# A change to a kernel

A Trainium2 kernel in raw Bass. Each change is traced through the code before it is run; then its result is given, and at the end why.

## The inputs

From the reference program:

~~~python
kernel_name = 'mk_lm_tower_d1_tok_ids1024_r4_4b7766'
~~~

The reference program's inputs, by name, type and shape:

~~~text
x: int32 [2, 2048]
L0_tok_emb_table: float32 [50257, 256]
L0_attn_Wqkv: float32 [256, 768]
L0_attn_bqkv: float32 [768]
L0_attn_Wout: float32 [256, 256]
L0_attn_bout: float32 [256]
L0_ffn_Wg: float32 [256, 8]
L0_ffn_bg: float32 [8]
L0_ffn_W1: float32 [8, 256, 1024]
L0_ffn_b1: float32 [8, 1024]
L0_ffn_W2: float32 [8, 1024, 256]
L0_ffn_b2: float32 [8, 256]
~~~

## The kernel

This version passes the check below. Parts that the changes do not touch are left out, as marked.

~~~python
from contextlib import ExitStack
import concourse.bass as bass
from concourse import mybir
F32 = mybir.dt.float32
F16 = mybir.dt.float16
BF16 = mybir.dt.bfloat16
I32 = mybir.dt.int32
U32 = mybir.dt.uint32
ALU = mybir.AluOpType
ACT = mybir.ActivationFunctionType
AX_X = mybir.AxisListType.X
P = 128
B, S, D = 2, 2048, 256
TOKENS = B * S
TILES = TOKENS // P
NB = S // P
DC = D // P
H, DH = 16, 16
PAIRS = H // 2
VW = DH + 1
E, F = 8, 1024
FC = F // P
TOPK = 2
GROUP = 4
GROUPS = TILES // GROUP
GT = GROUP * P
BLOCKS = B * (NB + 2)
PADDED = BLOCKS * P
REGION = TOKENS + P
SLOTS = TOPK * TOKENS // P + E - 1
SLOTS_RUN = SLOTS + SLOTS % 2
# ... lines 32 to 35 left out
HS = 16.0
YS = HS * WS
# ... lines 38 to 56 stand in the diff
        def sem(name):
            return top.enter_context(nc.semaphore(name))
        psum = top.enter_context(nc.psum_tensor("psum", [P, 8, 512], F32))
        psum16 = psum[:].bitcast(F16)
        w1_16 = keep("w1_16", [P, E * DC * 2 * F], F16)
        w2_16 = keep("w2_16", [P, E * FC * 2 * D], F16)
        b1_col = keep("b1_col", [P, E * FC], F32)
        wo16 = keep("wo16", [P, DC, 2, D], F16)
        wg16 = keep("wg16", [P, DC, 2, E], F16)
        bias3 = keep("bias3", [3, D + E], BF16)
        ones3 = keep("ones3", [3, P], BF16)
        ident16 = keep("ident16", [P, P], F16)
        ident32 = keep("ident32", [P, P], F32)
        before = keep("before", [P, P], BF16)
        ones_sq = keep("ones_sq", [P, P], BF16)
# ... lines 72 to 80 stand in the diff
            def sb(name, shape, dt):
                return ph.enter_context(nc.sbuf_tensor(name, shape, dt))
            idx_all = sb("idx_all", [P, TILES], I32)
            idx_col = sb("idx_col", [P, 2, GROUP], I32)
            h_t = sb("h_t", [P, 2, GROUP, D], F32)
            pe_xs = sb("pe_xs", [P, 2, GROUP, D], F32)
            x16 = sb("x16", [P, GROUP, 2, D], F16)
# ... lines 88 to 104 left out
            s_small = sem("small_loaded")
# ... lines 106 to 111 left out
            s_idx = sem("index_column_copied")
# ... lines 113 to 118 left out
            s_tr = sem("x_transposed")
# ... lines 120 to 155 left out
            def _(sp):
# ... lines 157 to 161 left out
                def load_weights(e, rows):
                    for r in rows:
# ... lines 164 to 167 left out
                        else:
                            src = w2[bass.ds(e * F + (r - 2) * 4 * P, 4 * P), :].rearrange("(c p) n -> p c n", p=P)
# ... lines 170 to 175 left out
                def step(i, r):
# ... lines 177 to 181 left out
                    for m in range(4):
                        sp.wait_ge(s_qk_lo, g * 4 + m + 1)
                        for part in range(3):
                            lo = (part == 2) if m < 2 else (part == 1)
                            if m < 2:
                                dst = q_stack[m % 2, part * P:(part + 1) * P, bass.ds(g * GT, GT)]
                            else:
                                dst = k_stack[m % 2, part * P:(part + 1) * P, bass.ds(g * GT + P + (g // (NB // GROUP)) * 2 * P, GT)]
# ... lines 190 to 201 left out
                sp.dma_start(own_weights[2][1], wout.rearrange("(c p) n -> p c n", p=P)).then_inc(s_w_in[2], 16)
                sp.dma_start(own_weights[3][1], wg.rearrange("(c p) n -> p c n", p=P)).then_inc(s_w_in[3], 16)
# ... lines 204 to 215 stand in the diff
                    for u in range(GROUP):
                        sp.wait_ge(s_h_out[r][u], GROUPS // 2 * 16)
            @block.gpsimd
            def _(pool):
                g_ = nc.gpsimd
                def gather(i, r, u):
                    t = (i * 2 + r) * GROUP + u
                    wait(pool, s_emb[r][u], i * 16)
                    g_.tensor_copy(idx_col[:, r, u:u + 1], idx_all[:, bass.ds(t, 1)]).then_inc(s_idx, 1)
# ... lines 225 to 365 left out
            def _(pe):
                def transpose(i, r):
                    g = i * 2 + r
                    wait(pe, s_xT, g * 2)
                    for u in range(GROUP):
                        pe.wait_ge(s_lo, g * GROUP + u + 1)
                        for c in range(2 * DC):
                            at = ((u % 2) * 4 + c) * P
                            last = nc.tensor.transpose(psum16[:, u // 2, at:at + P],
                                                       x16[:, u, c // DC, (c % DC) * P:(c % DC + 1) * P], ident16[:])
                        if u % 2:
                            last.then_inc(s_tr, 1)
# ... lines 378 to 403 left out
                transpose(0, 0)
# ... lines 405 to 433 stand in the diff
        self.k_stack = k_stack
        self.mask_tab = mask_tab
        self.minus_half = minus_half
        self.nc = nc
        self.ones3 = ones3
# ... lines 439 to 462 stand in the diff
        nonlocal n
        if last:
            ins.then_inc(done, 1)
            return
        ins.then_inc(step, 1)
        n += 1
        dve.wait_ge(step, n)
# ... lines 470 to 474 left out
    then(v_.scalar_tensor_tensor(out=out3, in0=tmp, scalar=sel[:, 1:2], in1=out3, op0=ALU.mult, op1=ALU.add))
    then(v_.tensor_tensor(row, row, tmp, ALU.subtract))
    then(v_.tensor_copy(tmp, row))
    then(v_.scalar_tensor_tensor(out=out3, in0=tmp, scalar=sel[:, 2:3], in1=out3, op0=ALU.mult, op1=ALU.add), last=True)
def held(eng, s_passed, *waits):
    for sem, v in waits:
        wait(eng, sem, v)
    eng.sem_inc(s_passed, 1)
def wait(eng, semaphore, value):
    if not isinstance(value, int) or value > 0:
        eng.wait_ge(semaphore, value)
def turns(eng, count, turn):
    turn(0)
    with eng.Fori(1, count) as i:
        turn(i)
ROUTE_STEPS = 16
def attend(k):
    nc, sem, psum, psum16 = k.nc, k.sem, k.psum, k.psum16
    ident16, ident32, bias3, ones3 = k.ident16, k.ident32, k.bias3, k.ones3
    with ExitStack() as ph:
        def sb(name, shape, dt):
            return ph.enter_context(nc.sbuf_tensor(name, shape, dt))
        RING = 4
# ... lines 498 to 501 left out
        hh = sb("hh", [P, 2, D], F32)
# ... lines 503 to 509 left out
        a16 = sb("a16", [P, 2, D], F16)
        stat = sb("stat2", [P, 6], F32)
# ... lines 512 to 518 stand in the diff
        gi = sb("gi", [P, 8], U32)
        member = sb("member", [P, E], BF16)
        pos_t = sb("pos_t", [P, RING, TOPK], I32)
# ... lines 522 to 533 left out
        s_h2 = sem("h2_added")
        s_h2o = sem("h2_stored")
        s_ln = sem("ln2_steps")
        s_var, s_rstd = sem("ln2_variance"), sem("ln2_inv_std")
        s_xhi, s_xlo = sem("x2_hi"), sem("x2_lo")
        s_xtr, s_x2T, s_gate = sem("x2_transposed"), sem("x2T_copied"), sem("gate_logits")
        s_gm, s_ge = sem("gate_max_negated"), sem("gate_exp")
        s_rt = sem("route_steps")
# ... lines 542 to 547 stand in the diff
        def over_tiles(eng, step, peeled=1):
# ... lines 549 to 560 left out
        def _(sp):
# ... lines 562 to 577 left out
            def load_values(i, u):
# ... lines 579 to 582 left out
                sp.dma_start(vs[:, r, :, :, :].rearrange("p j h w -> p j (h w)"),
                             k.v_rows[bass.ds(at, 3 * P), :].rearrange("(j p) n -> p j n", p=P)).then_inc(s_vl[r], 16)
            def load_residual(i, u):
                t = i * RING + u
                r = u % 2
                wait(sp, s_h2o, (t - 1) * 16)
                sp.dma_start(hh[:, r, :], k.h1_rows[bass.ds(t * P, P), :]).then_inc(s_h1[r], 16)
# ... lines 590 to 593 left out
                             mT[:]).then_inc(s_mrow[u], 16)
# ... lines 595 to 601 stand in the diff
                if known(t, 3):
                    load(*ahead(i, u, 3))
                    load_mask(*ahead(i, u, 3))
# ... lines 605 to 619 left out
            sp.wait_ge(s_h2o, TILES * 16)
        @block.gpsimd
        def _(pool):
            g_ = nc.gpsimd
            g_.memset(ks[:].rearrange("p r q t -> p (r q t)").bitcast(F32), 0.0).then_inc(s_zero, 1)
            def inv_std(t):
# ... lines 626 to 632 stand in the diff
            def body(i, u, t):
                for p in range(PAIRS):
                    held(pool, k.s_passed, (s_exp, t * PAIRS + p + 1))
                    pr = probs[:, p % 4, :, :, :]
                    g_.affine_select(out=pr[:, 0, :, :], in_=pr[:, 0, :, :], compare_op=ALU.is_ge, fill=0.0, base=0,
                                     pattern=[[0, 2], [-1, P]], channel_multiplier=1).then_inc(s_sel, 1)
                    g_.affine_select(out=pr[:, 2, :, :], in_=pr[:, 2, :, :], compare_op=ALU.is_ge, fill=0.0, base=0,
                                     pattern=[[0, 2], [1, P]], channel_multiplier=-1).then_inc(s_sel, 1)
                    if p == 2 and known(t, -2):
                        inv_std(t - 2)
                    if p in (4, 6) and known(t, -4):
                        scatter(*ahead(i, u, -4), t - 4, (p // 2 - 2,))
            over_tiles(pool, body)
            last = TILES // RING - 1
            inv_std(TILES - 2)
            scatter(last, 0, TILES - 4)
            inv_std(TILES - 1)
            for u in range(1, RING):
                scatter(last, u, TILES - RING + u)
            for u in range(RING):
                pool.wait_ge(s_sc1[u], TILES // RING * TOPK * 16)
        @block.scalar
        def _(act):
            a_ = nc.scalar
            def out_copy(t):
                wait(act, s_pv, t * PAIRS + PAIRS)
                wait(act, s_alo, t)
                a_.copy(oT[:], psum[:, 6, :]).then_inc(s_oT, 1)
            def att_hi(t):
                wait(act, s_att, t + 1)
                wait(act, s_atr, t)
                a_.copy(a16[:, 0, :], att).then_inc(s_ahi, 1)
            def x_hi(i, u, t):
                wait(act, s_ln, t * 3 + 3)
                wait(act, s_sc1[u], i * TOPK * 16)
                a_.copy(x16[:, u, 0:D], xs2[:]).then_inc(s_xhi, 1)
            def att_copy(t):
                wait(act, s_atr, t + 1)
                a_.copy(actT[:].rearrange("p c t -> p (c t)"), psum16[:, 7, 0:4 * P]).then_inc(s_aT, 1)
            def x_copy(t):
                wait(act, s_xtr, t + 1)
                a_.copy(actT[:].rearrange("p c t -> p (c t)"), psum16[:, 7, 0:4 * P]).then_inc(s_x2T, 1)
            def gate_exp(t):
                wait(act, s_gm, t + 1)
                wait(act, s_rt, t * ROUTE_STEPS)
                a_.activation(g8[:, 1, :], psum[:, 7, 0:E], ACT.Exp, bias=gs[:, 0:1], scale=1.0 / PS,
                              accum_out=gs[:, 1:2]).then_inc(s_ge, 1)
# ... lines 680 to 711 left out
        def _(dve):
# ... lines 713 to 745 left out
            def statistics(u, t, n):
                if n == 0:
                    wait(dve, s_h2, t + 1)
                    v_.bn_stats(stat[:], hh[:, u % 2, :]).then_inc(s_ln, 1)
# ... lines 750 to 752 left out
                if n == 2:
                    wait(dve, s_ln, t * 3 + 2)
                    v_.tensor_scalar(rstd[:, 0:1], mv[:, 1:2], EPS, XS ** -2, ALU.add, ALU.mult).then_inc(s_var, 1)
            def norm2(u, t):
                wait(dve, s_rstd, t + 1)
                wait(dve, s_xlo, t)
                v_.tensor_scalar(xs2[:], hh[:, u % 2, :], mv[:, 0:1], rstd[:, 1:2], ALU.subtract, ALU.mult).then_inc(s_ln, 1)
            def x_lo(u, t):
                wait(dve, s_xhi, t + 1)
                v_.tensor_tensor(x16[:, u, D:2 * D], xs2[:], x16[:, u, 0:D], ALU.subtract).then_inc(s_xlo, 1)
            def gate_max(t):
                held(dve, k.s_passed, (s_gate, t + 1))
                v_.max(g8[:, 0, :], psum[:, 7, 0:E]).then_inc(s_rt, 1)
# ... lines 766 to 772 stand in the diff
                    wait(dve, s_ge, t + 1)
                    v_.reciprocal(gs[:, 2:3], gs[:, 1:2]).then_inc(s_rt, 1)
                if n == 1:
                    made(0)
                    v_.tensor_scalar(g8[:, 2, :], g8[:, 1, :], gs[:, 2:3], None, ALU.mult).then_inc(s_rt, 1)
                if n == 2:
                    held(dve, k.s_passed, (s_rt, t * ROUTE_STEPS + 2 + 1))
                    v_.max(g8[:, 3, :], g8[:, 2, :]).then_inc(s_rt, 1)
# ... lines 781 to 787 left out
                if n == 5:
                    made(3)
                    v_.tensor_copy(g8[:, 4, :], gi[:]).then_inc(s_rt, 1)
                if n == 6:
                    made(4)
                    v_.reciprocal(gs[:, 4:5], gs[:, 3:4]).then_inc(s_rt, 1)
                if n == 7:
                    made(5)
                    v_.tensor_scalar(g8[:, 5, :], k.iota_e[:], g8[:, 4, 0:1], None, ALU.is_equal).then_inc(s_rt, 1)
                if n == 8:
                    made(5)
# ... lines 799 to 813 stand in the diff
                    wait(dve, s_pos, t)
                    v_.tensor_tensor(g8[:, 7, :], psum[:, 7, 16:16 + E], k.base[:, r, :], ALU.add).then_inc(s_rt, 1)
                if n == 1:
                    v_.tensor_tensor(k.base[:, 1 - r, :], psum[:, 7, 16 + E:16 + 2 * E], k.base[:, r, :], ALU.add).then_inc(s_rt, 1)
                if n in (2, 3):
                    made(0)
                    c = n - 2
# ... lines 821 to 829 stand in the diff
            for t in range(2):
# ... lines 831 to 834 left out
            def step(i, u, t):
# ... lines 836 to 838 left out
                for s in range(H):
                    if known(t, 2):
                        maxima(*ahead(i, u, 2), t + 2, s)
                    if known(t, -2):
                        at = ahead(i, u, -2)
                        if s == 1:
                            residual(*at, t - 2)
# ... lines 846 to 852 stand in the diff
                            norm2(at[1], t - 2)
                        if s == 12:
                            x_lo(at[1], t - 2)
                    if known(t, -3):
                        if s == 8:
# ... lines 858 to 872 stand in the diff
                residual(last, u, t)
# ... lines 874 to 885 stand in the diff
            x_lo(RING - 2, TILES - 2)
# ... lines 887 to 898 left out
        def _(pe):
# ... lines 900 to 949 left out
            def project(t):
                wait(pe, s_aT, t + 1)
                three_pass(psum[:, 7, 0:D], actT, k.wo16, ones3[:, 0:P], bias3[:, KEPT_OUT:KEPT_OUT + D]).then_inc(s_wo, 1)
# ... lines 953 to 959 stand in the diff
            def gate(t):
                wait(pe, s_x2T, t + 1)
                three_pass(psum[:, 7, 0:E], actT, k.wg16, ones3[:, 0:P], bias3[:, KEPT_G:KEPT_G + E]).then_inc(s_gate, 1)
            def projection_read(t):
                wait(pe, s_h2, min(t + 1, TILES) if isinstance(t, int) else t + 1)
            def rank(t):
# ... lines 966 to 968 left out
                nc.tensor.matmul(psum[:, 7, 16 + E:16 + 2 * E], k.ones_sq[:], member[:], start=True, stop=True).then_inc(s_rank, 1)
# ... lines 970 to 1014 left out
            for u in (RING - 2, RING - 1):
# ... lines 1016 to 1022 stand in the diff
    def then(ins):
        ins.then_inc(s_step, 1)
        step[0] += 1
        dve.wait_ge(s_step, step[0])
# ... lines 1027 to 1035 stand in the diff
    then(v_.tensor_copy(si[:, 0, :], up))
    then(v_.tensor_scalar(si[:, 1, :], si[:, 0, :], P.bit_length() - 1, None, ALU.arith_shift_right))
    then(v_.tensor_copy(tiles, si[:, 1, :]))
# ... lines 1039 to 1061 stand in the diff
        def sb(name, shape, dt):
# ... lines 1063 to 1092 stand in the diff
    nc, sem, psum, psum16 = k.nc, k.sem, k.psum, k.psum16
# ... lines 1094 to 1100 stand in the diff
        y = sb("y", [P, 2, D], F32)
        b2_all = sb("b2_all", [P, E * D], F32)
        s_b2 = sem("b2_loaded")
        s_x = [sem(f"rows_loaded{u}") for u in range(2)]
        s_tr = [sem(f"rows_transposed{u}") for u in range(2)]
        s_xT = [sem(f"rows_T_copied{u}") for u in range(2)]
        s_h = [sem(f"hidden_made{u}") for u in range(2)]
# ... lines 1108 to 1115 stand in the diff
            return eng.value_load(k.slot_tab[0:1, which, bass.ds(s, 1)], min_val=0, max_val=top)
        @block.sync
        def _(sp):
            sp.dma_start(b2_all[:], k.b2.to_broadcast([P, E * D])).then_inc(s_b2, 16)
# ... lines 1120 to 1134 stand in the diff
        @block.scalar
        def _(act):
            def turn(i):
                for u in range(2):
                    e = entry(act, 0, i * 2 + u)
                    wait(act, s_lo[u], i * 2)
                    for f in range(FC):
                        wait(act, s_h[u], i * 2 + f // 4 + 1)
                        nc.scalar.activation(gel[:, u, f, :], psum[:, 2 + 2 * u + f // 4, (f % 4) * P:(f % 4 + 1) * P],
                                             ACT.Gelu_apprx_tanh, bias=k.b1_col[:, bass.ds(e * FC + f, 1)],
                                             scale=1.0 / PS).then_inc(s_g[u], 1)
            turns(act, SLOTS_RUN // 2, turn)
        @block.vector
        def _(dve):
            v_ = nc.vector
            def y_copy(i, u):
                dve.wait_ge(s_y[u], i + 1)
# ... lines 1152 to 1158 stand in the diff
                    dve.wait_ge(s_g[u], i * FC + half * 4 + 4)
                    if half == 0:
                        wait(dve, s_y[u], i)
                    v_.tensor_scalar(h16[:, u, 0, c, :], gel[:, u, c, :], HS, None, ALU.mult).then_inc(s_hi[u], 1)
                    dve.wait_ge(s_hi[u], i * 2 + half + 1)
                    v_.scalar_tensor_tensor(out=h16[:, u, 1, c, :], in0=gel[:, u, c, :], scalar=HS, in1=h16[:, u, 0, c, :],
                                            op0=ALU.mult, op1=ALU.subtract).then_inc(s_lo[u], 1)
            def x_copy(i, u):
                dve.wait_ge(s_tr[u], i + 1)
                wait(dve, s_h[u], i * 2)
                v_.tensor_copy(xT[:, u, :, :].rearrange("p c t -> p (c t)"), psum16[:, u, 0:4 * P]).then_inc(s_xT[u], 1)
            dve.wait_ge(s_b2, 16)
            x_copy(0, 0)
            def step(i, u, first, last):
# ... lines 1173 to 1178 stand in the diff
            step(0, 1, False, False)
            with dve.Fori(1, SLOTS_RUN // 2 - 1) as i:
                step(i, 0, False, False)
                step(i, 1, False, False)
            step(SLOTS_RUN // 2 - 1, 0, False, False)
            step(SLOTS_RUN // 2 - 1, 1, False, True)
            y_copy(SLOTS_RUN // 2 - 1, 1)
        @block.tensor
        def _(pe):
            def transpose(i, u):
                pe.wait_ge(s_x[u], (i + 1) * 16)
                wait(pe, s_xT[u], i)
                for c in range(2 * DC):
                    last = nc.tensor.transpose(psum16[:, u, c * P:(c + 1) * P], xin[:, u, c * P:(c + 1) * P], k.ident16[:])
                last.then_inc(s_tr[u], 1)
            def hidden(i, u, e):
                pe.wait_ge(s_xT[u], i + 1)
                wait(pe, s_g[u], i * FC)
                for f in range(FC):
                    ps = psum[:, 2 + 2 * u + f // 4, (f % 4) * P:(f % 4 + 1) * P]
# ... lines 1199 to 1224 left out
            with pe.Fori(1, SLOTS_RUN // 2 - 1) as i:
                step(i, 0, False, False)
                step(i, 1, False, False)
# ... lines 1228 to 1295 stand in the diff
    inv = np.power(10000.0, (np.float32(-2.0) * i / np.float32(D)).astype(np.float64)).astype(np.float32)
    ang = pos[:, None] * inv[None, :]
    table = np.stack([np.sin(ang.astype(np.float64)), np.cos(ang.astype(np.float64))], axis=-1)
    return np.tile(table.reshape(S, D).astype(np.float32), (B, 1))
def window_masks(np):
# ... lines 1301 to 1305 left out
    return np.tile(np.where(inside, 0, NEG_BITS).reshape(NB * P, 3 * P).astype(np.uint16), (B, 1))
def kernel(x, L0_tok_emb_table, L0_attn_Wqkv, L0_attn_bqkv, L0_attn_Wout, L0_attn_bout, L0_ffn_Wg, L0_ffn_bg,
# ... lines 1308 to 1317 left out
    row = np.concatenate([lay(bqkv)[0], np.asarray(L0_attn_bout), np.asarray(L0_ffn_bg)])
# ... lines 1319 to 1321 left out
    arrays = {
# ... lines 1323 to 1333 left out
        "part_sel": np.eye(3, dtype=np.float32),
        "mask_tab": window_masks(np),
        "valid_row": np.tile(valid.reshape(1, 1, -1), (1, PAIRS, 1)),
        "iota8": np.tile(np.arange(E, dtype=np.float32), (P, 1)),
# ... lines 1338 to 1348 stand in the diff
~~~

## The check

Each version is built for the chip and then run in the instruction-level simulator with its race detector on. The run must end, and the outputs must be finite and agree with the reference within bounds. A version can fail by a data race, a semaphore race, a deadlock, NaN or inf, wrong values, a read of memory that it has not written, or a refusal by the build. The simulator fills memory that was never written with NaN and refuses most reads of bytes that still belong to an earlier tile. The race detector takes semaphore waits and drains, with what follows from them, as order. Queue order serves between TensorE's matmuls and transposes, except in the row-tile case below; on another engine it does not order a compute instruction's write after an earlier compute instruction's read, whatever the distance. It also counts as data races, when nothing orders them, two engines on one PSUM bank and 32-partition quadrant, reads included; two matmuls from different row tiles of one tiling mode into one bank and quadrant; and two Pool instructions in which different Q7 cores both read or both write the same 16 partitions, the cores being counted from each operand's start partition. A wait on an engine's compute instruction covers its earlier compute instructions. Most reads of SBUF or PSUM bytes last written under another tensor's name are refused, padding included.

## Change 1, to the kernel above

~~~diff
--- before.py
+++ after.py
@@ -38,19 +38,18 @@
 SCALE = 1.0 / D ** 0.5
 NEG_BITS = 0xF149
 ONES_ROW = 112
+XW = 2 * D + 8
 OB_QKV, OB_OUT, OB_G, OB_2 = 0, 3 * D, 4 * D, 4 * D + E
 KEPT_OUT, KEPT_G = 0, D
 WROWS = 4
 def build(nc, x_idx, emb, pe_tab, wqkv, wout, wg, w1, b1, w2, b2, biases, part_sel,
-          mask_tab, valid_row, iota8, slot_iota, region_base, part_col, out):
+          mask_tab, valid_row, iota8, slot_iota, region_base, part_col, token_of, out):
     dram = lambda n, s, d: nc.dram_tensor(n, s, d, kind="Internal").ap()
     q_stack = dram("q_stack", (2, 3 * P, TOKENS), F16)
     k_stack = dram("k_stack", (2, 3 * P, PADDED), F16)
     v_rows = dram("v_rows", (PADDED, H * VW), F32)
     h1_rows = dram("h1_rows", (TOKENS, D), F32)
-    h2_rows = dram("h2_rows", (TOKENS, D), F32)
-    x_lists = dram("x_lists", (E * REGION, 2 * D), F16)
-    y_slots = dram("y_slots", (SLOTS_RUN * P, D), F32)
+    x_lists = dram("x_lists", (E * REGION, XW), F16)
     with ExitStack() as top:
         def keep(name, shape, dt):
             return top.enter_context(nc.sbuf_tensor(name, shape, dt))
@@ -72,9 +71,8 @@
         minus_half = keep("minus_half", [P, 1], F32)
         iota_e = keep("iota_e", [P, E], F32)
         base = keep("base", [P, 2, E], F32)
-        pos_all = keep("pos_all", [P, TILES * TOPK], F32)
-        y_pos = keep("y_pos", [P, TILES * TOPK], I32)
-        w_all = keep("w_all", [P, TILES * TOPK], F32)
+        token_no = keep("token_no", [P, TILES], I32)
+        slot_expert = keep("slot_expert", [P, SLOTS_RUN], F32)
         slot_tab = keep("slot_tab", [1, 2, SLOTS_RUN], I32)
         s_passed = sem("waits_passed")
         with ExitStack() as ph:
@@ -204,12 +202,13 @@
                 sp.dma_start(sel[:], part_sel).then_inc(s_bias_in, 16)
                 sp.dma_start(brow[:], biases).then_inc(s_bias_in, 16)
                 load_positions(0, 1)
-                for dst, src in ((iota_e[:], iota8), (base[:, 0, :], region_base), (b1_col[:], b1)):
+                for dst, src in ((iota_e[:], iota8), (base[:, 0, :], region_base), (b1_col[:], b1),
+                                 (token_no[:], token_of)):
                     sp.dma_start(dst, src).then_inc(s_small, 16)
                 store_h(0, 0)
                 load_weights(0, range(WROWS))
                 group_turns(sp, step)
-                sp.wait_ge(s_small, 3 * 16)
+                sp.wait_ge(s_small, 4 * 16)
                 sp.wait_ge(s_qk_out, GROUPS * 12 * 16)
                 sp.wait_ge(s_v_out, GROUPS * 16)
                 for r in two:
@@ -405,29 +404,27 @@
                 pe.wait_ge(s_w_lo, WROWS)
                 pe.wait_ge(s_bias, 2)
                 group_turns(pe, step)
-        shared = Shared(b1_col=b1_col, b2=b2, base=base, before=before, bias3=bias3,
-                        h1_rows=h1_rows, h2_rows=h2_rows, ident16=ident16, ident32=ident32, iota_e=iota_e,
-                        k_stack=k_stack, mask_tab=mask_tab, minus_half=minus_half, nc=nc, ones3=ones3,
-                        ones_sq=ones_sq, out=out, part_col=part_col, pos_all=pos_all, psum=psum,
-                        psum16=psum16, q_stack=q_stack, s_passed=s_passed, sem=sem, slot_iota=slot_iota,
-                        slot_tab=slot_tab, v_rows=v_rows, valid_row=valid_row, w1_16=w1_16, w2_16=w2_16,
-                        w_all=w_all, wg16=wg16, wo16=wo16, x_lists=x_lists, y_pos=y_pos, y_slots=y_slots)
+        shared = Shared(b1_col=b1_col, b2=b2, base=base, before=before, bias3=bias3, h1_rows=h1_rows,
+                        ident16=ident16, ident32=ident32, iota_e=iota_e, k_stack=k_stack, mask_tab=mask_tab,
+                        minus_half=minus_half, nc=nc, ones3=ones3, ones_sq=ones_sq, out=out,
+                        part_col=part_col, psum=psum, psum16=psum16, q_stack=q_stack, s_passed=s_passed,
+                        sem=sem, slot_expert=slot_expert, slot_iota=slot_iota, slot_tab=slot_tab,
+                        token_no=token_no, v_rows=v_rows, valid_row=valid_row, w1_16=w1_16, w2_16=w2_16,
+                        wg16=wg16, wo16=wo16, x_lists=x_lists)
         attend(shared)
         plan(shared)
         experts(shared)
-        combine(shared)
 class Shared:
-    def __init__(self, b1_col, b2, base, before, bias3, h1_rows, h2_rows, ident16, ident32, iota_e,
-                 k_stack, mask_tab, minus_half, nc, ones3, ones_sq, out, part_col, pos_all, psum, psum16,
-                 q_stack, s_passed, sem, slot_iota, slot_tab, v_rows, valid_row, w1_16, w2_16, w_all, wg16,
-                 wo16, x_lists, y_pos, y_slots):
+    def __init__(self, b1_col, b2, base, before, bias3, h1_rows, ident16, ident32, iota_e, k_stack, mask_tab,
+                 minus_half, nc, ones3, ones_sq, out, part_col, psum, psum16, q_stack, s_passed, sem,
+                 slot_expert, slot_iota, slot_tab, token_no, v_rows, valid_row, w1_16, w2_16, wg16, wo16,
+                 x_lists):
         self.b1_col = b1_col
         self.b2 = b2
         self.base = base
         self.before = before
         self.bias3 = bias3
         self.h1_rows = h1_rows
-        self.h2_rows = h2_rows
         self.ident16 = ident16
         self.ident32 = ident32
         self.iota_e = iota_e
@@ -439,24 +436,22 @@
         self.ones_sq = ones_sq
         self.out = out
         self.part_col = part_col
-        self.pos_all = pos_all
         self.psum = psum
         self.psum16 = psum16
         self.q_stack = q_stack
         self.s_passed = s_passed
         self.sem = sem
+        self.slot_expert = slot_expert
         self.slot_iota = slot_iota
         self.slot_tab = slot_tab
+        self.token_no = token_no
         self.v_rows = v_rows
         self.valid_row = valid_row
         self.w1_16 = w1_16
         self.w2_16 = w2_16
-        self.w_all = w_all
         self.wg16 = wg16
         self.wo16 = wo16
         self.x_lists = x_lists
-        self.y_pos = y_pos
-        self.y_slots = y_slots
 def split_bias(dve, v_, row, tmp, out3, scale, sel, step, done):
     n = 0
     def then(ins, last=False):
@@ -512,7 +507,7 @@
         mv = sb("mv2", [P, 2], F32)
         rstd = sb("rstd2", [P, 2], F32)
         xs2 = sb("xs2", [P, D], F32)
-        x16 = sb("x16_2", [P, RING, 2 * D], F16)
+        x16 = sb("x16_2", [P, RING, XW], F16)
         actT = sb("actT", [P, 2 * DC, P], F16)
         g8 = sb("g8", [P, 12, E], F32)
         gs = sb("gs", [P, 8], F32)
@@ -542,6 +537,7 @@
         s_mem, s_rank, s_pos = sem("members_marked"), sem("ranks_made"), sem("positions_made")
         s_sc1 = [sem(f"rows_scattered{u}") for u in range(RING)]
         s_po = sem("output_bank_zeroed")
+        s_tok = sem("token_number_copied")
         block = ph.enter_context(nc.Block())
         def ahead(i, u, n):
             return i + (u + n) // RING, (u + n) % RING
@@ -595,7 +591,7 @@
             def store(i, u):
                 t = i * RING + u
                 wait(sp, s_ln, t * 3 + 3)
-                sp.dma_start(k.h2_rows[bass.ds(t * P, P), :], hh[:, u % 2, :]).then_inc(s_h2o, 16)
+                sp.dma_start(k.out[bass.ds(t * P, P), :], hh[:, u % 2, :]).then_inc(s_h2o, 16)
             def body(i, u, t):
                 if known(t, 1):
                     max_row(*ahead(i, u, 1))
@@ -626,7 +622,10 @@
                 wait(pool, s_var, t + 1)
                 g_.tensor_tensor(rstd[:, 1:2], rstd[:, 0:1], k.minus_half[:], ALU.pow).then_inc(s_rstd, 1)
             def scatter(i, u, t, experts=(0, 1)):
-                held(pool, k.s_passed, (s_pos, t + 1))
+                wait(pool, s_pos, t + 1)
+                if 0 in experts:
+                    g_.tensor_copy(x16[:, u, 2 * D:2 * D + 2].bitcast(I32), k.token_no[:, bass.ds(t, 1)]).then_inc(s_tok, 1)
+                held(pool, k.s_passed, (s_tok, t + 1))
                 for c in experts:
                     g_.indirect_dma_start(k.x_lists, bass.IndirectOffsetOnAxis(pos_t[:, u, c:c + 1], 0), x16[:, u, :], None)\
                       .then_inc(s_sc1[u], 16)
@@ -766,7 +765,7 @@
                 wait(dve, s_rt, t * ROUTE_STEPS + 1)
                 wait(dve, s_ge, t)
                 v_.tensor_scalar(gs[:, 0:1], g8[:, 0, 0:1], -1.0 / PS, None, ALU.mult).then_inc(s_gm, 1)
-            def route(t, n):
+            def route(u, t, n):
                 def made(m):
                     wait(dve, s_rt, t * ROUTE_STEPS + 2 + m)
                 if n == 0:
@@ -799,15 +798,17 @@
                     v_.tensor_scalar(g8[:, 6, :], k.iota_e[:], g8[:, 4, 1:2], None, ALU.is_equal).then_inc(s_rt, 1)
                 if n == 9:
                     made(6)
-                    v_.tensor_scalar(k.w_all[:, bass.ds(t * TOPK, TOPK)], g8[:, 3, 0:TOPK], gs[:, 4:5], None,
+                    v_.tensor_scalar(x16[:, u, 2 * D + 2:2 * D + 6].bitcast(F32), g8[:, 3, 0:TOPK], gs[:, 4:5], None,
                                      ALU.mult).then_inc(s_rt, 1)
                 if n == 10:
+                    v_.tensor_copy(x16[:, u, 2 * D + 6:2 * D + 8].bitcast(F32), g8[:, 4, 0:1]).then_inc(s_rt, 1)
+                if n == 11:
                     made(8)
                     wait(dve, s_rank, t)
                     v_.tensor_tensor(member[:], g8[:, 5, :], g8[:, 6, :], ALU.add).then_inc(s_mem, 1)
             def place(i, u, t, n):
                 def made(m):
-                    wait(dve, s_rt, t * ROUTE_STEPS + 12 + m)
+                    wait(dve, s_rt, t * ROUTE_STEPS + 13 + m)
                 r = u % 2
                 if n == 0:
                     wait(dve, s_rank, t + 1)
@@ -821,9 +822,6 @@
                     v_.tensor_tensor_reduce(out=g8[:, 8 + c, :], in0=g8[:, 5 + c, :], in1=g8[:, 7, :], scale=1.0, scalar=0.0,
                                             op0=ALU.mult, op1=ALU.add, accum_out=g8[:, 10, c:c + 1]).then_inc(s_rt, 1)
                 if n == 4:
-                    made(3)
-                    v_.tensor_copy(k.pos_all[:, bass.ds(t * TOPK, TOPK)], g8[:, 10, 0:TOPK]).then_inc(s_rt, 1)
-                if n == 5:
                     made(3)
                     wait(dve, s_sc1[u], i * TOPK * 16)
                     v_.tensor_copy(pos_t[:, u, :], g8[:, 10, 0:TOPK]).then_inc(s_pos, 1)
@@ -846,7 +844,7 @@
                         if s in (2, 3, 4):
                             statistics(at[1], t - 2, s - 2)
                     if known(t, -4) and s in (4, 5, 6):
-                        for n in (2 * (s - 4), 2 * (s - 4) + 1):
+                        for n in ((0, 1), (2, 3), (4,))[s - 4]:
                             place(*ahead(i, u, -4), t - 4, n)
                     if known(t, -2):
                         if s == 9:
@@ -858,15 +856,15 @@
                             gate_max(t - 3)
                         if s >= 10:
                             for n in ((0,), (1,), (2,), (3, 4), (5, 6), (7, 8))[s - 10]:
-                                route(t - 3, n)
+                                route(ahead(i, u, -3)[1], t - 3, n)
                     if known(t, -1):
                         if s == 11:
                             normalise(t - 1)
                         if s == 14:
                             att_lo(t - 1)
                 if known(t, -3):
-                    route(t - 3, 9)
-                    route(t - 3, 10)
+                    for n in (9, 10, 11):
+                        route(ahead(i, u, -3)[1], t - 3, n)
             over_tiles(dve, step, peeled=2)
             last = TILES // RING - 1
             def add_residual(u, t):
@@ -874,12 +872,12 @@
                 for n in range(3):
                     statistics(u, t, n)
             def place_all(u, t):
-                for n in range(6):
+                for n in range(5):
                     place(last, u, t, n)
             def route_all(t):
                 gate_max(t)
-                for n in range(11):
-                    route(t, n)
+                for n in range(12):
+                    route(t % RING, t, n)
             add_residual(RING - 2, TILES - 2)
             place_all(RING - 4, TILES - 4)
             norm2(RING - 2, TILES - 2)
@@ -953,7 +951,7 @@
             def x_transpose(u, t):
                 wait(pe, s_xlo, t + 1)
                 projection_read(t + 1)
-                wait(pe, s_rt, t * ROUTE_STEPS - (ROUTE_STEPS - 13))
+                wait(pe, s_rt, t * ROUTE_STEPS - (ROUTE_STEPS - 14))
                 for c in range(2 * DC):
                     last = nc.tensor.transpose(psum16[:, 7, c * P:(c + 1) * P], x16[:, u, c * P:(c + 1) * P], ident16[:])
                 last.then_inc(s_xtr, 1)
@@ -1016,7 +1014,7 @@
                 x_transpose(u, TILES - RING + u)
                 gate(TILES - RING + u)
                 rank(TILES - RING + u)
-def slot_table(dve, k, s_step, s_tail, s_in, pcol, tail, sl, sg, se, si, move):
+def slot_table(dve, k, s_step, s_tail, s_in, pcol, tail, sl, sg, se, si, rows, s_rows):
     v_ = k.nc.vector
     n = SLOTS_RUN
     step = [0]
@@ -1027,9 +1025,11 @@
     dve.wait_ge(s_in, 2 * 16)
     final = k.base[:, 0, :]
     v_.tensor_scalar(tail[:], final, pcol[:, 0:1], None, ALU.add).then_inc(s_tail, 1)
-    up, rest, tiles, ends = (se[:, j, :] for j in range(4))
-    iota, slot, exp_, skipped, row = (sl[0:1, j, :] for j in range(5))
-    ends_0, tiles_0 = ends[0:1, :], tiles[0:1, :]
+    dve.wait_ge(s_rows, 1)
+    v_.tensor_scalar(rows[:, 2 * D:2 * D + 2].bitcast(I32), pcol[:, 0:1], float(TOKENS), None, ALU.add).then_inc(s_tail, 1)
+    up, last, tiles, ends = (se[:, j, :] for j in range(4))
+    slot, skipped, row, past, behind = (sl[:, j, :] for j in range(1, 6))
+    iota, exp_ = sl[:, 0, :], k.slot_expert[:]
     then(v_.scalar_tensor_tensor(out=up, in0=k.iota_e[:], scalar=-float(REGION), in1=final,
                                  op0=ALU.mult, op1=ALU.add))
     then(v_.tensor_scalar(up, up, float(P - 1), None, ALU.add))
@@ -1039,23 +1039,21 @@
     then(v_.tensor_copy(ends[:, 0:1], tiles[:, 0:1]))
     for e in range(1, E):
         then(v_.tensor_tensor(ends[:, e:e + 1], ends[:, e - 1:e], tiles[:, e:e + 1], ALU.add))
-    then(v_.tensor_scalar(rest[:, 0:1], ends[:, E - 1:E], -1.0, None, ALU.add))
-    then(v_.tensor_scalar(slot, iota, rest[0:1, 0:1], None, ALU.min))
-    then(v_.tensor_tensor(sg[:, 0, :, :], slot.unsqueeze(2).to_broadcast([1, n, E]), ends_0.unsqueeze(1).to_broadcast([1, n, E]), ALU.is_ge))
-    then(v_.tensor_tensor(sg[:, 1, :, :], sg[:, 0, :, :], tiles_0.unsqueeze(1).to_broadcast([1, n, E]), ALU.mult))
+    then(v_.tensor_scalar(last[:, 0:1], ends[:, E - 1:E], -1.0, None, ALU.add))
+    then(v_.tensor_scalar(slot, iota, last[:, 0:1], None, ALU.min))
+    then(v_.tensor_tensor(sg[:, 0, :, :], slot.unsqueeze(2).to_broadcast([P, n, E]), ends.unsqueeze(1).to_broadcast([P, n, E]), ALU.is_ge))
+    then(v_.tensor_tensor(sg[:, 1, :, :], sg[:, 0, :, :], tiles.unsqueeze(1).to_broadcast([P, n, E]), ALU.mult))
     then(v_.tensor_reduce(exp_, sg[:, 0, :, :], AX_X, ALU.add))
     then(v_.tensor_reduce(skipped, sg[:, 1, :, :], AX_X, ALU.add))
     then(v_.tensor_tensor(row, slot, skipped, ALU.subtract))
     then(v_.tensor_scalar(row, row, float(P), None, ALU.mult))
     then(v_.scalar_tensor_tensor(out=row, in0=exp_, scalar=float(REGION), in1=row, op0=ALU.mult, op1=ALU.add))
-    then(v_.tensor_copy(k.slot_tab[:, 0, :], exp_))
-    then(v_.tensor_copy(k.slot_tab[:, 1, :], row))
-    gap = up
-    then(v_.tensor_scalar(gap, tiles, float(P), -float(REGION), ALU.mult, ALU.add))
-    for e in range(1, E):
-        then(v_.tensor_scalar(move[:, 0, :], k.pos_all[:], float(e * REGION), gap[:, e - 1:e], ALU.is_ge, ALU.mult))
-        then(v_.tensor_tensor(move[:, 1 + e % 2, :], move[:, 0, :], k.pos_all[:] if e == 1 else move[:, 1 + (e - 1) % 2, :], ALU.add))
-    then(v_.tensor_copy(k.y_pos[:], move[:, 1 + (E - 1) % 2, :]))
+    then(v_.tensor_scalar(past, iota, ends[:, E - 1:E], None, ALU.is_ge))
+    then(v_.tensor_scalar(behind, row, -1.0, final[:, E - 1:E], ALU.mult, ALU.add))
+    then(v_.tensor_tensor(behind, behind, past, ALU.mult))
+    then(v_.tensor_tensor(row, row, behind, ALU.add))
+    then(v_.tensor_copy(k.slot_tab[:, 0, :], exp_[0:1, :]))
+    then(v_.tensor_copy(k.slot_tab[:, 1, :], row[0:1, :]))
 def plan(k):
     nc, sem = k.nc, k.sem
     with ExitStack() as ph:
@@ -1063,30 +1061,33 @@
             return ph.enter_context(nc.sbuf_tensor(name, shape, dt))
         tail = sb("tail", [P, E], I32)
         pcol = sb("pcol", [P, 1], F32)
-        zrow = sb("zrow", [P, 2 * D], F16)
-        sl = sb("sl", [1, 5, SLOTS_RUN], F32)
-        move = sb("move", [P, 3, TILES * TOPK], F32)
-        sg = sb("sg", [1, 2, SLOTS_RUN, E], F32)
+        rows = sb("empty_rows", [P, XW], F16)
+        spare = sb("spare_rows", [P, D], F32)
+        sl = sb("sl", [P, 6, SLOTS_RUN], F32)
+        sg = sb("sg", [P, 2, SLOTS_RUN, E], F32)
         se = sb("se", [P, 4, E], F32)
         si = sb("si", [P, 2, E], I32)
-        s_in, s_zrow = sem("plan_constants_loaded"), sem("zero_row_made")
-        s_tail, s_tail_out = sem("tail_rows_made"), sem("tails_zeroed")
+        s_in, s_rows, s_spare = sem("plan_constants_loaded"), sem("empty_rows_zeroed"), sem("spare_rows_zeroed")
+        s_tail, s_tail_out, s_spare_out = sem("tail_rows_made"), sem("tails_stored"), sem("spare_rows_stored")
         s_tab = sem("slot_table_steps")
         block = ph.enter_context(nc.Block())
         @block.sync
         def _(sp):
             sp.dma_start(pcol[:], k.part_col).then_inc(s_in, 16)
-            sp.dma_start(sl[0:1, 0, :], k.slot_iota).then_inc(s_in, 16)
+            sp.dma_start(sl[:, 0, :], k.slot_iota.to_broadcast([P, SLOTS_RUN])).then_inc(s_in, 16)
+            sp.wait_ge(s_spare, 1)
+            sp.dma_start(k.out[TOKENS:TOKENS + P, :], spare[:]).then_inc(s_spare_out, 16)
+            sp.wait_ge(s_spare_out, 16)
         @block.vector
         def _(dve):
-            slot_table(dve, k, s_tab, s_tail, s_in, pcol, tail, sl, sg, se, si, move)
+            slot_table(dve, k, s_tab, s_tail, s_in, pcol, tail, sl, sg, se, si, rows, s_rows)
         @block.gpsimd
         def _(pool):
-            nc.gpsimd.memset(zrow[:], 0.0).then_inc(s_zrow, 1)
-            pool.wait_ge(s_zrow, 1)
-            pool.wait_ge(s_tail, 1)
+            nc.gpsimd.memset(rows[:], 0.0).then_inc(s_rows, 1)
+            nc.gpsimd.memset(spare[:], 0.0).then_inc(s_spare, 1)
+            pool.wait_ge(s_tail, 2)
             for e in range(E):
-                nc.gpsimd.indirect_dma_start(k.x_lists, bass.IndirectOffsetOnAxis(tail[:, e:e + 1], 0), zrow[:], None)\
+                nc.gpsimd.indirect_dma_start(k.x_lists, bass.IndirectOffsetOnAxis(tail[:, e:e + 1], 0), rows[:], None)\
                   .then_inc(s_tail_out, 16)
             pool.wait_ge(s_tail_out, E * 16)
 def experts(k):
@@ -1094,7 +1095,9 @@
     with ExitStack() as ph:
         def sb(name, shape, dt):
             return ph.enter_context(nc.sbuf_tensor(name, shape, dt))
-        xin = sb("xin", [P, 2, 2 * D], F16)
+        xin = sb("xin", [P, 2, XW], F16)
+        token = sb("token", [P, 2], I32)
+        weight = sb("weight", [P, 2, 3], F32)
         xT = sb("xT_e", [P, 2, 2 * DC, P], F16)
         gel = sb("gel", [P, 2, FC, P], F32)
         h16 = sb("h16", [P, 2, 2, FC, P], F16)
@@ -1108,8 +1111,10 @@
         s_g = [sem(f"gelu_made{u}") for u in range(2)]
         s_hi, s_lo = [sem(f"hidden_hi{u}") for u in range(2)], [sem(f"hidden_lo{u}") for u in range(2)]
         s_y = [sem(f"y_made{u}") for u in range(2)]
+        s_m = [sem(f"token_and_weight_made{u}") for u in range(2)]
+        s_yb = [sem(f"y_bias_added{u}") for u in range(2)]
         s_yc = [sem(f"y_copied{u}") for u in range(2)]
-        s_yo = [sem(f"y_stored{u}") for u in range(2)]
+        s_yo = [sem(f"y_added_to_output{u}") for u in range(2)]
         block = ph.enter_context(nc.Block())
         def entry(eng, which, s):
             top = (E - 1, (E - 1) * REGION + TOKENS)[which]
@@ -1120,15 +1125,16 @@
             def turn(i):
                 for u in range(2):
                     row = entry(sp, 1, i * 2 + u)
-                    wait(sp, s_tr[u], i)
+                    wait(sp, s_m[u], i * 4)
                     sp.dma_start(xin[:, u, :], k.x_lists[bass.ds(row, P), :]).then_inc(s_x[u], 16)
             turns(sp, SLOTS_RUN // 2, turn)
         @block.gpsimd
         def _(pool):
             def turn(i):
                 for u in range(2):
-                    wait(pool, s_yc[u], i + 1)
-                    pool.dma_start(k.y_slots[bass.ds((i * 2 + u) * P, P), :], y[:, u, :]).then_inc(s_yo[u], 16)
+                    held(pool, k.s_passed, (s_yc[u], i + 1), (s_yo[1 - u], (i + u) * 16))
+                    nc.gpsimd.indirect_dma_start(k.out, bass.IndirectOffsetOnAxis(token[:, u:u + 1], 0), y[:, u, :], None,
+                                                 compute_op=ALU.add).then_inc(s_yo[u], 16)
             turns(pool, SLOTS_RUN // 2, turn)
             for u in range(2):
                 pool.wait_ge(s_yo[u], SLOTS_RUN // 2 * 16)
@@ -1152,7 +1158,21 @@
                 wait(dve, s_yo[u], i * 16)
                 e = entry(dve, 0, i * 2 + u)
                 v_.scalar_tensor_tensor(out=y[:, u, :], in0=psum[:, 6 + u, 0:D], scalar=1.0 / YS,
-                                        in1=b2_all[:, bass.ds(e * D, D)], op0=ALU.mult, op1=ALU.add).then_inc(s_yc[u], 1)
+                                        in1=b2_all[:, bass.ds(e * D, D)], op0=ALU.mult, op1=ALU.add).then_inc(s_yb[u], 1)
+                dve.wait_ge(s_yb[u], i + 1)
+                v_.tensor_scalar(y[:, u, :], y[:, u, :], weight[:, u, 2:3], None, ALU.mult).then_inc(s_yc[u], 1)
+            def tokens(i, u):
+                dve.wait_ge(s_x[u], (i + 1) * 16)
+                wait(dve, s_yo[u], i * 16)
+                v_.tensor_copy(token[:, u:u + 1], xin[:, u, 2 * D:2 * D + 2].bitcast(I32)).then_inc(s_m[u], 1)
+                w = xin[:, u, 2 * D + 2:2 * D + 8].bitcast(F32)
+                e = k.slot_expert[:, bass.ds(i * 2 + u, 1)]
+                v_.scalar_tensor_tensor(out=weight[:, u, 0:1], in0=w[:, 2:3], scalar=e, in1=w[:, 0:1],
+                                        op0=ALU.is_equal, op1=ALU.mult).then_inc(s_m[u], 1)
+                v_.scalar_tensor_tensor(out=weight[:, u, 1:2], in0=w[:, 2:3], scalar=e, in1=w[:, 1:2],
+                                        op0=ALU.not_equal, op1=ALU.mult).then_inc(s_m[u], 1)
+                dve.wait_ge(s_m[u], i * 4 + 3)
+                v_.tensor_tensor(weight[:, u, 2:3], weight[:, u, 0:1], weight[:, u, 1:2], ALU.add).then_inc(s_m[u], 1)
             def split(i, u):
                 for half in range(2):
                     c = slice(half * 4, half * 4 + 4)
@@ -1173,6 +1193,7 @@
                 if not last:
                     x_copy(*((i, 1) if u == 0 else (i + 1, 0)))
                 split(i, u)
+                tokens(i, u)
                 if not first:
                     y_copy(*((i, 0) if u == 1 else (i - 1, 1)))
             step(0, 0, True, False)
@@ -1228,68 +1249,6 @@
             step(SLOTS_RUN // 2 - 1, 0, False, False)
             step(SLOTS_RUN // 2 - 1, 1, False, True)
             outputs(SLOTS_RUN // 2 - 1, 1, entry(pe, 0, SLOTS_RUN - 1))
-def combine(k):
-    nc, sem = k.nc, k.sem
-    with ExitStack() as ph:
-        def sb(name, shape, dt):
-            return ph.enter_context(nc.sbuf_tensor(name, shape, dt))
-        R = 4
-        idx = sb("idx_c", [P, R, TOPK], I32)
-        yy = sb("yy", [P, R, TOPK, D], F32)
-        h2 = sb("h2_c", [P, R, D], F32)
-        o1 = sb("o1", [P, R, D], F32)
-        o2 = sb("o2", [P, R, D], F32)
-        s_idx = sem("combine_index_copied")
-        s_y = [sem(f"expert_rows_gathered{u}") for u in range(R)]
-        s_h2 = [sem(f"residual_loaded{u}") for u in range(R)]
-        s_o1, s_o2 = sem("first_expert_added"), sem("second_expert_added")
-        s_out = [sem(f"output_stored{u}") for u in range(R)]
-        block = ph.enter_context(nc.Block())
-        @block.gpsimd
-        def _(pool):
-            g_ = nc.gpsimd
-            def turn(i):
-                for u in range(R):
-                    t = i * R + u
-                    wait(pool, s_y[u], i * (TOPK * 16))
-                    g_.tensor_copy(idx[:, u, :], k.y_pos[:, bass.ds(t * TOPK, TOPK)]).then_inc(s_idx, 1)
-                    held(pool, k.s_passed, (s_idx, t + 1), (s_o2, i * R))
-                    for c in range(TOPK):
-                        g_.indirect_dma_start(yy[:, u, c, :], None, k.y_slots,
-                                              bass.IndirectOffsetOnAxis(idx[:, u, c:c + 1], 0)).then_inc(s_y[u], 16)
-            turns(pool, TILES // R, turn)
-        @block.sync
-        def _(sp):
-            def turn(i):
-                for u in range(R):
-                    wait(sp, s_o1, i * R)
-                    sp.dma_start(h2[:, u, :], k.h2_rows[bass.ds((i * R + u) * P, P), :]).then_inc(s_h2[u], 16)
-            turns(sp, TILES // R, turn)
-        @block.scalar
-        def _(act):
-            def turn(i):
-                for u in range(R):
-                    wait(act, s_o2, i * R + u + 1)
-                    act.dma_start(k.out[bass.ds((i * R + u) * P, P), :], o2[:, u, :]).then_inc(s_out[u], 16)
-            turns(act, TILES // R, turn)
-            for u in range(R):
-                act.wait_ge(s_out[u], TILES // R * 16)
-        @block.vector
-        def _(dve):
-            v_ = nc.vector
-            def turn(i):
-                for u in range(R):
-                    t = i * R + u
-                    wait(dve, s_h2[u], (i + 1) * 16)
-                    wait(dve, s_y[u], (i + 1) * (TOPK * 16))
-                    wait(dve, s_o2, i * R)
-                    v_.scalar_tensor_tensor(out=o1[:, u, :], in0=yy[:, u, 0, :], scalar=k.w_all[:, bass.ds(t * TOPK, 1)],
-                                            in1=h2[:, u, :], op0=ALU.mult, op1=ALU.add).then_inc(s_o1, 1)
-                    wait(dve, s_o1, t + 1)
-                    wait(dve, s_out[u], i * 16)
-                    v_.scalar_tensor_tensor(out=o2[:, u, :], in0=yy[:, u, 1, :], scalar=k.w_all[:, bass.ds(t * TOPK + 1, 1)],
-                                            in1=o1[:, u, :], op0=ALU.mult, op1=ALU.add).then_inc(s_o2, 1)
-            turns(dve, TILES // R, turn)
 def position_table(np):
     pos = np.arange(S, dtype=np.float32)
     i = np.arange(D // 2, dtype=np.float32)
@@ -1338,11 +1297,12 @@
         "slot_iota": np.arange(SLOTS_RUN, dtype=np.float32).reshape(1, -1),
         "region_base": np.tile(np.arange(E, dtype=np.float32) * REGION, (P, 1)),
         "part_col": np.arange(P, dtype=np.float32).reshape(P, 1),
+        "token_of": np.arange(TOKENS, dtype=np.int32).reshape(TILES, P).T,
     }
     arrays = {n: np.ascontiguousarray(a) for n, a in arrays.items()}
     nc = bacc.Bacc("TRN2", target_bir_lowering=False, num_devices=1)
     ins = [nc.dram_tensor(n, a.shape, mybir.dt.from_np(a.dtype), kind="ExternalInput").ap() for n, a in arrays.items()]
-    out = nc.dram_tensor("out", (TOKENS, D), F32, kind="ExternalOutput").ap()
+    out = nc.dram_tensor("out", (TOKENS + P, D), F32, kind="ExternalOutput").ap()
     build(nc, *ins, out)
     r = run_bass_kernel_spmd(nc, [arrays], core_ids=[0])
-    return r.results[0]["out"].reshape(B, S, D)
+    return r.results[0]["out"][:TOKENS].reshape(B, S, D)
~~~

### Trace

1. The diff, in order.
- XW = 520; `x_lists` widens; `h2_rows`, `y_slots` go; `token_of` is a new argument.
- Kept: `pos_all`, `y_pos`, `w_all` (256 B each) give way to `token_no` (128 B) and `slot_expert` (288 B).
- `s_small` now counts four loads.
- `Shared` is re-plumbed; `combine` goes.
- attend: `x16` is [P, 4, 520], `s_tok` is new, h2 is stored into `k.out`, Pool copies the token number, DVE writes weights and first expert into `x16`, and `s_rt` steps shift.
- plan: `slot_table` on 128 partitions, `rows` with token numbers, `spare` zeros to `out[4096:4224]`, past-the-end slots redirected.
- experts: `tokens`, `token`, `weight`, `s_m`, `s_yb`; the y store becomes an accumulating scatter.
- host: `out` has 4224 rows, sliced on return.

2. Arguments. The dict ends `part_col`, `token_of`; `build` ends `part_col, token_of, out`. They match. `token_of` is int32 [128, 32], like `token_no`. Its load is the fourth on `s_small`, waited by `sp.wait_ge(s_small, 4 * 16)` before attend's block.

3. `s_rt` per tile. gate_max gives 1, route 0..10 give 11 (total 12), place 0..3 give 4: 16 = ROUTE_STEPS. Route's `made(m)` waits 2+m: step m is increment 2+m, right. Place step 0 is increment 13, and `13 + m` agrees. x_transpose waits (t-1)*16+14, which is place n=1, the last reader of bank 7's rank columns. `gate_exp` waits t*16, still the full previous tile. In the loop, place(t-4) at s=4..6 precedes gate_max(t-3), so tiles do not interleave. The tail uses range(5) and range(12), covering all steps.

4. Could route's weight write into `x16[:, u, 514:518]` meet tile t-4's scatter, still reading slot u? `x_hi` waits `s_sc1[u], i * TOPK * 16` on ACT; x_lo waits s_xhi, x_transpose s_xlo, the copy s_xtr, gate s_x2T, gate_max s_gate, and route follows. The scatter has landed. PE and ACT touch only columns 0:512 of the slot. Byte 1028 is a multiple of 4. Step 10 reads `g8[:, 4, 0:1]` from step 5, covered by `made(6)` just before; the next write of that row waits later increments.

5. Pool's token copy writes columns 512:514 after `wait(pool, s_pos, t + 1)`; `place` n=4 waited `s_sc1[u]` before that increment, so slot u is free. That DVE increment also covers the weight and expert columns. The scatter waits `s_tok` t+1. In the loop p=4 copies and scatters expert 0, p=6 scatters expert 1 without another copy; in the tail `experts=(0, 1)` copies once. One increment per tile: 32 in all. All 520 columns are written before the first read. Copy operands start at partition 0, so each core keeps its own partitions.

6. Does any instruction see these bits as F16? The low half of an fp32 weight can look like an F16 NaN, and the scatter and the `xin` load move the row as F16. These are same-dtype DMA copies, no cast. PE reads only columns 0:512; DVE reads 512:520 through bitcasts. No arithmetic sees the pattern. Whether the simulator objects to NaN patterns in a plain copy is not shown; it remains a risk, not a finding.

7. plan. `rows` is zeroed by Pool (s_rows), DVE waits 1 and writes 4096+p, `s_tail` reaches 2, Pool waits 2. `tail` and `rows` are both covered. `spare` is stored after s_spare, and sp waits its landing. `slot_iota` (1, 72) is broadcast into `sl[:, 0, :]`; `s_in` 32 covers it and pcol. Every later DVE step goes through `then`, which waits. sg is 4608 B per partition and plan holds only the kept tensors besides small ones, so space is not close.

8. Slots past the end. With total T tiles, iota >= T gives past = 1, row + (final[7]-row) = final[7], where 128 empty rows lie. Token numbers there are 4096..4223, weights 0, so nothing is counted twice. Partial tiles run into the same kind of tail; at most 4096+127 < 4224 rows. The bound (E-1)*REGION+TOKENS holds for final[7].

9. experts, `xin` reuse. SP now waits `s_m[u], i * 4`, not `s_tr`. Could PE still read the old row? tokens(i-1,u) follows x_copy(i-1,u) on DVE, which waited `s_tr[u]` at i. Closed transitively, and s_m also covers the new column reads.

10. Does that wait create a cycle? Load (1,0) needs s_m[0]=4 from tokens(0,0), in DVE step(0,0). x_copy(1,0) sits in step(0,1), later. Load (1,1) needs tokens(0,1), in step(0,1); x_copy(1,1) is in step(1,0). A middle trip is alike. PE's `step` is left out; its last flag is true only at (35,1), as in DVE, consistent with transposing one slot ahead.
tokens(i,u) waits `s_yo[u]` i*16, needing y_copy(i-1,u): for u=0 in step(i-1,1), for u=1 in step(i,0), both earlier.

11. `weight`. y_copy(i,u) reads `weight[:, u, 2:3]` without waiting on s_m = 4i+4. Is this stale? tokens(i,u) comes one step earlier on DVE, and `dve.wait_ge(s_yb[u], i + 1)` waits for an instruction after it, which covers it. Rewriting token and weight waits s_yo, whose scatter waited s_yc, after the reads. The sum waits s_m 4i+3, all increments from DVE in order.
Values: (first==e)*w0 + (first!=e)*w1 is right for both choices.

12. The accumulating scatter. The Trainium skill's DMA page warns that an accumulate reads and later writes with nothing holding the bytes, and that a repeated index within one DMA loses additions. Between DMAs: u=0 waits s_yo[1] at i*16, u=1 waits s_yo[0] at (i+1)*16, so one is in flight. At i=0, u=0 the zero wait is skipped; the last pair waits 35*16 and 36*16. Within one DMA: an expert's list holds a token once, and empty rows have distinct 4096+p. The base h2 rows landed before attend ended (`s_h2o, TILES * 16`), spare rows in plan. The issue comes from GpSimd, as accumulate requires.

13. Removed combine waits: its producers are gone too. Final completion is the s_yo wait at 36*16 on both.

14. Weighing. No printed line fails. The riskiest new access is the accumulating scatter into `out`, closed by `held(pool, k.s_passed, (s_yc[u], i + 1), (s_yo[1 - u], (i + u) * 16))`. The remaining doubt is the packed fp32 bits travelling in an F16 row, and the unseen PE step. The forecast is a pass.

Verdict before the run: it passes the check (chance of passing: 77 in 100).

### Result

The version produced NaN or inf.

~~~text
NonfiniteError: x16_2 has 8 nan elements, 0.01201923076923077%
~~~

## Trying a fix

The message counts 8 NaN elements in `x16_2`, 0.01201923076923077% of the view: 66560 elements, or 128 * 520, one slot `x16[:, u, :]` of XW columns. Only the scatter reads all 520 as F16. Route step 9 now writes two F32 weights per partition there, so 256 low halves are arbitrary bits; about one in 32 has all five F16 exponent bits set, hence roughly 8. Step 6 left this as a risk. The packed columns in the scatter's F16 view set it off. A repair must move the same bytes under an integer dtype. The tail scatter and the `xin` load share `x_lists`, and the load would meet the same patterns, so all three transfers and the DRAM tensor change. Splitting off the weights would need more DMAs.

~~~diff
--- before.py
+++ after.py
@@ -50,5 +50,5 @@
     v_rows = dram("v_rows", (PADDED, H * VW), F32)
     h1_rows = dram("h1_rows", (TOKENS, D), F32)
-    x_lists = dram("x_lists", (E * REGION, XW), F16)
+    x_lists = dram("x_lists", (E * REGION, XW // 2), I32)
     with ExitStack() as top:
         def keep(name, shape, dt):
@@ -628,5 +628,5 @@
                 held(pool, k.s_passed, (s_tok, t + 1))
                 for c in experts:
-                    g_.indirect_dma_start(k.x_lists, bass.IndirectOffsetOnAxis(pos_t[:, u, c:c + 1], 0), x16[:, u, :], None)\
+                    g_.indirect_dma_start(k.x_lists, bass.IndirectOffsetOnAxis(pos_t[:, u, c:c + 1], 0), x16[:, u, :].bitcast(I32), None)\
                       .then_inc(s_sc1[u], 16)
             def body(i, u, t):
@@ -1088,5 +1088,5 @@
             pool.wait_ge(s_tail, 2)
             for e in range(E):
-                nc.gpsimd.indirect_dma_start(k.x_lists, bass.IndirectOffsetOnAxis(tail[:, e:e + 1], 0), rows[:], None)\
+                nc.gpsimd.indirect_dma_start(k.x_lists, bass.IndirectOffsetOnAxis(tail[:, e:e + 1], 0), rows[:].bitcast(I32), None)\
                   .then_inc(s_tail_out, 16)
             pool.wait_ge(s_tail_out, E * 16)
@@ -1127,5 +1127,5 @@
                     row = entry(sp, 1, i * 2 + u)
                     wait(sp, s_m[u], i * 4)
-                    sp.dma_start(xin[:, u, :], k.x_lists[bass.ds(row, P), :]).then_inc(s_x[u], 16)
+                    sp.dma_start(xin[:, u, :].bitcast(I32), k.x_lists[bass.ds(row, P), :]).then_inc(s_x[u], 16)
             turns(sp, SLOTS_RUN // 2, turn)
         @block.gpsimd
~~~

Each row stays 1040 bytes, now 260 I32 words, and every slot starts on a 4-byte boundary. Both sides of each transfer have the same dtype, so no cast occurs and integers hold no NaN. Compute reads keep their F16, F32 and I32 views of the right columns. Semaphores and space totals do not change. The risk is a later fault that the stop hid, chiefly in the plan block or in the accumulating scatter, though their waits trace cleanly; a pass is likely. Chance of passing: 83 in 100.

The patched version passed the check.

The run confirms that the F16 reading was the fault and that no second one lay behind it; the patched version was not run on a chip. The patch only quiets the check: the same 1,040 bytes per row move in the same order, and nothing of the change is given up. The bitcasts on the tail scatter and on the `xin` load follow from the one `x_lists` dtype and were not tested alone. The sentence "A repair must move the same bytes under an integer dtype" is too strict: splitting off the weights, which the same paragraph names, would also end the F16 reading of them.

## Why change 1 failed

The rule, which the run supports, is that this simulator judges NaN by the dtype of the operand that a DMA reads, although the copy computes nothing. The Trainium skill's page on DMA calls the default operation a memcpy, and there is no cast here, so the bytes moved are the same under either dtype and only the checker objects (chip not run). Before the change the weights stood in `w_all`, an F32 tensor, and `x16` held only fp16 values.

The trace in hindsight. Step 6 went wrong. It found the mechanism, "The low half of an fp32 weight can look like an F16 NaN", then closed with "No arithmetic sees the pattern" and left the simulator's view as "a risk, not a finding". The check as stated lists NaN or inf as a failure of its own, beside wrong values, so an F16 operand holding such a pattern was a candidate in itself.

A count would have settled how likely that is. With several NaNs to be expected in each tile's slot, over 32 tiles, a run without one is practically excluded on every schedule. Step 14's "No printed line fails" is false for the scatter that reads `x16[:, u, :]`; the step repeated the doubt and still ranked it below the accumulating scatter.

The semaphore counts in steps 3, 9, 10 and 12, and the sizes in steps 1 and 7, recount correctly, and the patched version passed with all of them unchanged.

To carry over. When a change packs fp32 or integer words into a float16 tensor, work out which F16 patterns their halves can form and how many per tile, then look for any read that takes those columns as F16, a plain DMA included. This simulator reports such a NaN although a copy moves the bytes unchanged.
